# A change to a kernel

A Trainium2 kernel in raw Bass. Each change is traced through the code before it is run; then its result is given, and at the end why.

## The inputs

From the reference program:

~~~python
kernel_name = 'mk_cond_seq_d2_seqx_r8_d9d811'
~~~

The reference program's inputs, by name, type and shape:

~~~text
x: float32 [32, 32, 128]
cond_1024: float32 [32, 128]
L0_cond_w_ada: float32 [128, 768]
L0_cond_b_ada: float32 [768]
L0_cond_w_qkv: float32 [128, 384]
L0_cond_w_proj: float32 [128, 128]
L0_cond_b_proj: float32 [128]
L0_cond_w_mlp1: float32 [128, 512]
L0_cond_b_mlp1: float32 [512]
L0_cond_w_mlp2: float32 [512, 128]
L0_cond_b_mlp2: float32 [128]
L1_cond_Wq: float32 [128, 128]
L1_cond_bq: float32 [128]
L1_cond_Wk: float32 [128, 128]
L1_cond_bk: float32 [128]
L1_cond_Wv: float32 [128, 128]
L1_cond_bv: float32 [128]
L1_cond_Wo: float32 [128, 128]
L1_cond_bo: float32 [128]
L1_cond_W1: float32 [128, 256]
L1_cond_b1: float32 [256]
L1_cond_W2: float32 [256, 128]
L1_cond_b2: float32 [128]
L1_cond_Wada: float32 [128, 768]
L1_cond_bada: float32 [768]
~~~

## The kernel

This version passes the check below. Lines that stand in the diff are not repeated here, as marked.

~~~python
from contextlib import ExitStack
import numpy as np
import concourse.bass as bass
import concourse.mybir as mybir
F32 = mybir.dt.float32
ALU = mybir.AluOpType
ACT = mybir.ActivationFunctionType
AX_X = mybir.AxisListType.X
P = 128
BATCH, SEQ = 32, 32
HEADS, CH = 16, 8
SEQ_PER_TILE = P // SEQ
TILES = BATCH * SEQ // P
GROUPS = 4
HPG = HEADS // GROUPS
QUAD = 32
EPS = 1e-6
Q_LOW = P // CH
Q_HIGH = SEQ // Q_LOW
VW = CH + 1
FF = (4, 2)
GELU = (ACT.Gelu_apprx_tanh, ACT.Gelu)
SCORE_SCALE = (1.0 / CH, 1.0 / float(np.sqrt(np.float32(CH))))
CHUNKS = 2
CT = TILES // CHUNKS
CW = CT * P
CSEQ = CT * SEQ_PER_TILE
HALF = 2
HALVES = CT // HALF
COND0 = 0
MASK0 = COND0 + BATCH
IDENT0 = MASK0 + HPG
BIAS0 = IDENT0 + P
B_ADA = (BIAS0, BIAS0 + 6)
B_O = (BIAS0 + 12, BIAS0 + 13)
B_FF1 = (BIAS0 + 14, BIAS0 + 18)
B_FF2 = (BIAS0 + 20, BIAS0 + 21)
B_Q, B_K, B_V = BIAS0 + 22, BIAS0 + 23, BIAS0 + 24
VEC_COLS = BIAS0 + 25
W_ADA, W_Q, W_K, W_V = 0, 6 * P, 7 * P, 8 * P
W_O, W_FF1 = 9 * P, 10 * P
W_FF2 = tuple(W_FF1 + f * P for f in FF)
# ... lines 43 to 92 stand in the diff
    with ExitStack() as ctx:
        def sb(name, shape):
            return ctx.enter_context(nc.sbuf_tensor(name, shape, F32))
        def bank(name):
            return ctx.enter_context(nc.psum_tensor(name, [P, 512], F32))
        def sem(name):
            return ctx.enter_context(nc.semaphore(name))
        x_tok = sb("x_tok", [P, TILES, P])
        vec = sb("vec", [P, VEC_COLS])
        w = [sb("w0", [P, W_COLS[0]]), sb("w1", [P, W_COLS[1]])]
        e_cond = sb("e_cond", [P, BATCH])
        s_cond = sb("s_cond", [P, BATCH])
        ada = sb("ada", [P, 2, 6, BATCH])
        b_ada1 = sb("b_ada1", [P, 2, 6])
        bk_mask = sb("bk_mask", [P, HPG])
        half_neg = sb("half_neg", [P, CT])
        stats = sb("stats", [P, CHUNKS, CT, 6])
        mean_var = sb("mean_var", [P, CHUNKS, CT, 2])
        var_eps = sb("var_eps", [P, CHUNKS, CT])
        rstd = sb("rstd", [P, CHUNKS, CT])
        x_hat = sb("x_hat", [P, CHUNKS, CT, P])
        x_mod = sb("x_mod", [P, CHUNKS, CW])
        qT = sb("qT", [P, CHUNKS, CW])
        kT_mask = sb("kT_mask", [P, CHUNKS, HPG, CW])
        v_own = sb("v_own", [P, CHUNKS, CT, HEADS, SEQ_PER_TILE, VW])
        row_max = sb("row_max", [P, CHUNKS, GROUPS, CT * HPG])
        probs = sb("probs", [P, CHUNKS, GROUPS, CW])
        probs_T = sb("probs_T", [P, CHUNKS, GROUPS, CW])
        sum_inv = sb("sum_inv", [P, CHUNKS, HALVES, HALF * HEADS])
        att = sb("att", [P, CHUNKS, CW])
        att_T = sb("att_T", [P, CHUNKS, CW])
        att_rows = sb("att_rows", [P, CHUNKS, HEADS, CW // Q_LOW])
        gated = sb("gated", [P, CHUNKS, CW])
        hidden = sb("hidden", [P, CHUNKS, max(FF), CW])
        lin = [bank(f"lin{n}") for n in range(LIN_BANKS)]
        vecb = [bank(f"vecb{n}") for n in range(CHUNKS * VEC_BANKS)]
        scb = [bank(f"scb{n}") for n in range(SCORE_BANKS)]
        x_in = [sem(f"x_in{c}") for c in range(CHUNKS)]
        vec_in = sem("vec_in")
        w_first_in = [sem("w0_first_in"), sem("w1_first_in")]
        w_rest_in = [sem("w0_rest_in"), sem("w1_rest_in")]
        exp_cond = sem("exp_cond")
# ... lines 135 to 141 stand in the diff
        stats_done = sem("stats_done")
        aggr_done = sem("aggr_done")
        var_ready = sem("var_ready")
        rstd_ready = sem("rstd_ready")
        hat_ready = sem("hat_ready")
        mod_ready = sem("mod_ready")
        lin_ready = sem("lin_ready")
        lin_taken = sem("lin_taken")
        vec_ready = [sem(f"vec_ready{c}") for c in range(CHUNKS)]
        vec_taken = [sem(f"vec_taken{c}") for c in range(CHUNKS)]
        scores_ready = sem("scores_ready")
        scores_taken = sem("scores_taken")
        max_ready = sem("max_ready")
        probs_ready = sem("probs_ready")
# ... lines 156 to 162 stand in the diff
        out_done = sem("out_done")
        ident = vec[:, IDENT0:IDENT0 + P]
        def column(n):
            return vec[:, n:n + 1]
        def lin_bank(use):
            return lin[use % LIN_BANKS]
        def vec_bank(chunk, use):
            return vecb[VEC_BANKS * chunk + use % VEC_BANKS]
        def by_seq(ap):
            return ap.rearrange("p (s k) -> p s k", k=SEQ)
# ... lines 173 to 178 stand in the diff
            sp.dma_start(vec[:], vectors).then_inc(vec_in, 16)
            sp.dma_start(w[0][:, 0:W_FIRST], weights0[:, 0:W_FIRST]).then_inc(w_first_in[0], 16)
            for c in range(CHUNKS):
                sp.dma_start(x_tok[:, CT * c:CT * (c + 1), :],
                             x[:, CW * c:CW * (c + 1)].rearrange("p (t f) -> p t f", f=P)).then_inc(x_in[c], 16)
            sp.dma_start(w[0][:, W_FIRST:], weights0[:, W_FIRST:]).then_inc(w_rest_in[0], 16)
# ... lines 185 to 196 stand in the diff
        @block.gpsimd
        def _(pool):
            pool.memset(half_neg[:], -0.5).then_inc(exponent_ready, 1)
            for c in range(CHUNKS):
                pool.memset(v_own[:, c], 0.0).then_inc(v_zeroed, 1)
            pool.wait_ge(v_zeroed, CHUNKS)
            for b in range(SEQ_PER_TILE):
# ... lines 204 to 271 stand in the diff
            dve.tensor_scalar(bk_mask[:], vec[:, MASK0:MASK0 + HPG], column(B_K), None, ALU.mult).then_inc(consts_ready, 1)
            dve.tensor_copy(b_ada1[:].rearrange("p l n -> p (l n)"), vec[:, BIAS0:BIAS0 + 12]).then_inc(consts_ready, 1)
            dve.wait_ge(consts_ready, 2)
            dve.tensor_scalar(b_ada1[:, :, SCALE::3], b_ada1[:, :, SCALE::3], 1.0, None, ALU.add).then_inc(consts_ready, 1)
            dve.wait_ge(exp_cond, 1)
            dve.tensor_scalar(e_cond[:], e_cond[:], 1.0, None, ALU.add).then_inc(cond_step, 1)
            dve.wait_ge(cond_step, 1)
            dve.reciprocal(e_cond[:], e_cond[:]).then_inc(cond_step, 1)
# ... lines 280 to 393 stand in the diff
                    last = pe.matmul(dst[:, BATCH * n:BATCH * (n + 1)], w[layer][:, W_ADA + P * n:W_ADA + P * (n + 1)],
                                     s_cond[:], start=True, stop=True)
                last.then_inc(vec_ready[c], 1)
            def turn_tiles(dst, src, done):
# ... lines 398 to 436 stand in the diff
                            tile = HALF * half + t
                            q = slice(P * tile + SEQ * h, P * tile + SEQ * (h + 1))
# ... lines 439 to 476 stand in the diff
    a = {name: np.asarray(value) for name, value in inputs.items()}
    l0 = {k[8:]: v for k, v in a.items() if k.startswith("L0_cond_")}
    l1 = {k[8:]: v for k, v in a.items() if k.startswith("L1_cond_")}
    f32 = np.float32
    def columns(v):
        return v.reshape(-1, P).T
    def down(v):
        return v.reshape(-1, P, P).transpose(1, 0, 2).reshape(P, -1)
    masks = (np.arange(P)[:, None] // CH % HPG == np.arange(HPG)[None, :]).astype(f32)
    vectors = np.concatenate(
        [a["cond_1024"].T, masks, np.eye(P, dtype=f32), columns(l0["b_ada"]), columns(l1["bada"]),
         columns(l0["b_proj"]), columns(l1["bo"]), columns(l0["b_mlp1"]), columns(l1["b1"]),
         columns(l0["b_mlp2"]), columns(l1["b2"]), columns(l1["bq"]), columns(l1["bk"]), columns(l1["bv"])], axis=1)
    w_k, w_q, w_v = np.split(l0["w_qkv"], 3, axis=1)
    weights0 = np.concatenate([l0["w_ada"], w_q, w_k, w_v, l0["w_proj"], l0["w_mlp1"], down(l0["w_mlp2"])], axis=1)
    w_o1 = l1["Wo"].reshape(P // CH, CH, P).transpose(1, 0, 2).reshape(P, P)
    weights1 = np.concatenate([l1["Wada"], l1["Wq"], l1["Wk"], l1["Wv"], w_o1, l1["W1"], down(l1["W2"])], axis=1)
    arrays = {
        "x": np.ascontiguousarray(a["x"].reshape(TILES, P, P).transpose(1, 0, 2).reshape(P, -1)),
        "vectors": np.ascontiguousarray(vectors),
        "weights0": np.ascontiguousarray(weights0),
        "weights1": np.ascontiguousarray(weights1),
    }
    nc = bacc.Bacc("TRN2", target_bir_lowering=False, num_devices=1)
    args = [nc.dram_tensor(f"{name}_dram", v.shape, F32, kind="ExternalInput").ap() for name, v in arrays.items()]
    out = nc.dram_tensor("out_dram", (P, TILES * P), F32, kind="ExternalOutput").ap()
    scratch = nc.dram_tensor("scratch_dram", (CHUNKS, HEADS, CH, Q_LOW, CW // Q_LOW), F32, kind="Internal").ap()
    two_blocks(nc, *args, scratch, out)
    r = run_bass_kernel_spmd(nc, [{f"{name}_dram": v for name, v in arrays.items()}], core_ids=[0])
    y = r.results[0]["out_dram"]
    return np.asarray(y).reshape(P, TILES, P).transpose(1, 0, 2).reshape(BATCH, SEQ, P)
~~~

## The check

Each version is built for the chip and then run in the instruction-level simulator with its race detector on. The run must end, and the outputs must be finite and agree with the reference within bounds. A version can fail by a data race, a semaphore race, a deadlock, NaN or inf, wrong values, a read of memory that it has not written, or a refusal by the build. The simulator fills memory that was never written with NaN and refuses most reads of bytes that still belong to an earlier tile.

## Change 1, to the kernel above

~~~diff
--- before.py
+++ after.py
@@ -43,50 +43,108 @@
 W_COLS = tuple(W_FF2[n] + FF[n] * P for n in range(2))
 W_FIRST = 9 * P
 SHIFT, SCALE, GATE = 0, 1, 2
-def block_steps(layer, chunk):
-    def norm(part):
-        return [(("stat", layer, chunk, part), 1.0), (("hat", layer, chunk, part), 1.0),
-                (("mod", layer, chunk, part), 1.0)]
-    steps = norm(0) + [(("kqv", layer, chunk, 0), 2.0)]
-    if chunk == 0:
-        steps.insert(1, (("ada", layer, chunk, 0), 1.0))
-    for g in range(GROUPS):
-        steps.append((("scores", layer, chunk, g), 2.0))
-        if g:
-            steps.append((("turn", layer, chunk, g - 1), 1.0))
-    steps.append((("turn", layer, chunk, GROUPS - 1), 1.0))
-    steps += [(("pv", layer, chunk, h), 1.0) for h in range(HALVES)]
-    steps += [(("fold", layer, chunk, 0), FOLD_GAP[layer]), (("proj", layer, chunk, 0), 1.0), (("gate", layer, chunk, 0), 1.0), (("res", layer, chunk, 0), 1.0)]
-    steps += norm(1)
-    steps += [(("ff1", layer, chunk, f), 1.0) for f in range(FF[layer])]
-    steps += [(("ff2", layer, chunk, 0), 1.0), (("gate", layer, chunk, 1), 1.0), (("res", layer, chunk, 1), 1.0)]
+DUE = (
+    {
+        "cond": [2.1],
+        "ada": [4.2],
+        "stat": [0.0, 32.0],
+        "rstd": [1.5, 33.5],
+        "hat": [3.3, 35.0],
+        "turn_hat": [4.0, 36.0],
+        "mod": [5.0, 37.0],
+        "shift": [5.8, 38.0],
+        "k": [7.0],
+        "q": [8.0],
+        "v": [9.0],
+        "mask_k": [8.0],
+        "copy_q": [11.0],
+        "copy_v": [14.0],
+        "scores": [12.0, 13.5, 15.0, 16.5],
+        "max": [13.5, 15.0, 16.5, 18.0],
+        "sub": [13.9, 15.4, 16.9, 18.4],
+        "exp": [14.8, 16.3, 17.8, 19.3],
+        "turn": [15.5, 17.0, 18.5, 20.0],
+        "pv": [23.0, 24.5],
+        "norm": [24.5, 26.0],
+        "fold": [27.0],
+        "proj": [28.0],
+        "gate": [29.0, 47.0],
+        "turn_gate": [30.0, 48.0],
+        "res": [31.0, 49.0],
+        "ff1": [39.0, 40.0, 41.0, 42.0],
+        "gelu": [40.0, 41.0, 42.0, 43.0],
+        "ff2": [44.0],
+    },
+    {
+        "cond": [2.1],
+        "ada": [4.2],
+        "stat": [0.0, 32.0],
+        "rstd": [1.5, 33.5],
+        "hat": [3.3, 35.0],
+        "turn_hat": [4.0, 36.0],
+        "mod": [5.0, 37.0],
+        "shift": [5.8, 38.0],
+        "k": [7.0],
+        "q": [8.0],
+        "v": [9.0],
+        "mask_k": [8.0],
+        "copy_q": [11.0],
+        "copy_v": [14.0],
+        "scores": [12.0, 13.5, 15.0, 16.5],
+        "max": [13.5, 15.0, 16.5, 18.0],
+        "sub": [13.9, 15.4, 16.9, 18.4],
+        "exp": [14.8, 16.3, 17.8, 19.3],
+        "turn": [15.5, 17.0, 18.5, 20.0],
+        "pv": [23.0, 24.5],
+        "norm": [24.5, 26.0],
+        "fold": [27.0],
+        "proj": [32.0],
+        "gate": [33.0, 51.0],
+        "turn_gate": [34.0, 52.0],
+        "res": [35.0, 53.0],
+        "ff1": [43.0, 44.0],
+        "gelu": [44.0, 45.0],
+        "ff2": [48.0],
+    },
+)
+BLOCK = 50.0
+LAG = 18.0
+ONCE = ("cond", "ada")
+def schedule():
+    due = []
+    for chunk in range(CHUNKS):
+        for layer in range(2):
+            for kind, times in DUE[layer].items():
+                if kind not in ONCE or chunk == 0:
+                    due += [(at + BLOCK * layer + LAG * chunk, chunk, (kind, layer, chunk, part))
+                            for part, at in enumerate(times)]
+    steps = [step for _, _, step in sorted(due, key=lambda d: d[:2])]
+    in_written_order(steps, LIN_READER)
+    in_written_order(steps, {"scores": "max"})
+    in_written_order(steps, {"scores": "sub"})
     return steps
-FOLD_GAP = (1.0, 4.0)
-LAG = 18.0
-def schedule():
-    keyed = []
-    for chunk in range(CHUNKS):
-        at = LAG * chunk
-        for layer in range(2):
-            for step, weight in block_steps(layer, chunk):
-                keyed.append((at, chunk, step))
-                at += weight
-    return [step for _, _, step in sorted(keyed)]
+def in_written_order(steps, reader):
+    wanted = [(reader[s[0]],) + s[1:] for s in steps if s[0] in reader]
+    places = [i for i, s in enumerate(steps) if s[0] in reader.values()]
+    for place, step in zip(places, wanted):
+        steps[place] = step
+LIN_READER = {"k": "mask_k", "q": "copy_q", "v": "copy_v", "ff1": "gelu"}
 SCHEDULE = schedule()
-def nth(step):
-    return sum(s[0] == step[0] for s in SCHEDULE[:SCHEDULE.index(step) + 1])
-def lin_uses(step):
-    return {"kqv": 3, "ff1": 1}.get(step[0], 0)
-def vec_uses(step):
-    return {"ada": 1, "hat": 1, "pv": 1, "proj": 1, "gate": 1, "ff2": 1}.get(step[0], 0)
-def lin_before(step):
-    return sum(lin_uses(s) for s in SCHEDULE[:SCHEDULE.index(step)])
-def vec_before(step):
-    return sum(vec_uses(s) for s in SCHEDULE[:SCHEDULE.index(step)] if s[2] == step[2])
-def earlier(kind, layer, chunk, part):
+def nth(kind, layer, chunk, part=0):
+    at = SCHEDULE.index((kind, layer, chunk, part))
+    return sum(s[0] == kind for s in SCHEDULE[:at + 1])
+VEC_WRITERS = ("cond", "turn_hat", "pv", "proj", "turn_gate", "ff2")
+def lin_use(*writer):
+    return sum(s[0] in LIN_READER for s in SCHEDULE[:SCHEDULE.index(writer)])
+def vec_use(*writer):
+    return sum(s[0] in VEC_WRITERS and s[2] == writer[2] for s in SCHEDULE[:SCHEDULE.index(writer)])
+def taken(*writer):
+    return sum(s[0] in VEC_WRITERS and s[0] != "turn_gate" and s[2] == writer[2]
+               for s in SCHEDULE[:SCHEDULE.index(writer) + 1])
+def before(layer, part):
     if part:
-        return (kind, layer, chunk, 0)
-    return (kind, layer - 1, chunk, 1) if layer else None
+        return layer, 0
+    return (layer - 1, 1) if layer else None
 LIN_BANKS, SCORE_BANKS = 2, 2
 VEC_BANKS = 4 // CHUNKS
 def two_blocks(nc, x, vectors, weights0, weights1, scratch, out):
@@ -135,7 +193,6 @@
         cond_step = sem("cond_step")
         cond_ready = sem("cond_ready")
         consts_ready = sem("consts_ready")
-        ada_ready = sem("ada_ready")
         exponent_ready = sem("exponent_ready")
         v_zeroed = sem("v_zeroed")
         v_ones = sem("v_ones")
@@ -156,7 +213,7 @@
         probs_turned = sem("probs_turned")
         inv_ready = sem("inv_ready")
         att_turned = sem("att_turned")
-        att_folded = sem("att_folded")
+        att_biased = sem("att_biased")
         att_sent = [sem(f"att_sent{c}") for c in range(CHUNKS)]
         att_back = [sem(f"att_back{c}") for c in range(CHUNKS)]
         x_updated = sem("x_updated")
@@ -173,6 +230,10 @@
         def ada_of(layer, which, chunk):
             v = ada[:, layer, which, CSEQ * chunk:CSEQ * (chunk + 1)]
             return v.unsqueeze(2).broadcast_to([P, CSEQ, SEQ])
+        def run(parts):
+            for kind, layer, chunk, part in SCHEDULE:
+                if kind in parts:
+                    parts[kind](layer, chunk, part)
         block = ctx.enter_context(nc.Block())
         @block.sync
         def _(sp):
@@ -185,12 +246,12 @@
             sp.dma_start(w[1][:, 0:W_FIRST], weights1[:, 0:W_FIRST]).then_inc(w_first_in[1], 16)
             sp.dma_start(w[1][:, W_FIRST:], weights1[:, W_FIRST:]).then_inc(w_rest_in[1], 16)
             for c in range(CHUNKS):
-                sp.wait_ge(att_folded, nth(("fold", 1, c, 0)))
+                sp.wait_ge(att_biased, sum(s[0] == "fold" and s[1] == 1 for s in SCHEDULE[:SCHEDULE.index(("fold", 1, c, 0)) + 1]))
                 sp.dma_start(scratch[c].rearrange("h c l n -> (h c) (l n)"), att_T[:, c]).then_inc(att_sent[c], 16)
                 sp.wait_ge(att_sent[c], 16)
                 sp.dma_start(att_rows[:, c], scratch[c].rearrange("h c l n -> (c l) h n")).then_inc(att_back[c], 16)
             for c in range(CHUNKS):
-                sp.wait_ge(x_updated, nth(("res", 1, c, 1)))
+                sp.wait_ge(x_updated, nth("res", 1, c, 1))
                 sp.dma_start(out[:, CW * c:CW * (c + 1)],
                              x_tok[:, CT * c:CT * (c + 1), :].rearrange("p t f -> p (t f)")).then_inc(out_done, 16)
             sp.wait_ge(out_done, 16 * CHUNKS)
@@ -204,68 +265,64 @@
                 rows = slice(QUAD * b, QUAD * (b + 1))
                 pool.memset(v_own[rows, :, :, :, b, CH:VW], 1.0).then_inc(v_ones, 1)
                 pool.wait_ge(v_ones, b + 1)
-            def stat(step, layer, c, part):
-                pool.wait_ge(var_ready, nth(step))
+            def rstd_power(layer, c, part):
+                pool.wait_ge(var_ready, nth("stat", layer, c, part))
                 pool.wait_ge(exponent_ready, 1)
-                if earlier("hat", layer, c, part):
-                    pool.wait_ge(hat_ready, nth(earlier("hat", layer, c, part)))
+                if before(layer, part):
+                    lb, pb = before(layer, part)
+                    pool.wait_ge(hat_ready, nth("hat", lb, c, pb))
                 pool.tensor_tensor(rstd[:, c], var_eps[:, c], half_neg[:], ALU.pow).then_inc(rstd_ready, 1)
-            def mod(step, layer, c, part):
-                pool.wait_ge(vec_taken[c], vec_before(("hat", layer, c, part)) + 1)
+            def shift(layer, c, part):
+                pool.wait_ge(vec_taken[c], taken("turn_hat", layer, c, part))
                 pool.tensor_tensor(by_seq(x_mod[:, c]), by_seq(x_mod[:, c]), ada_of(layer, 3 * part + SHIFT, c),
                                    ALU.add).then_inc(mod_ready, 1)
-            for step in SCHEDULE:
-                if step[0] == "stat":
-                    stat(step, *step[1:])
-                if step[0] == "mod":
-                    mod(step, *step[1:])
+            run({"rstd": rstd_power, "shift": shift})
         @block.scalar
         def _(act):
             act.wait_ge(vec_in, 16)
             act.activation(e_cond[:], vec[:, COND0:COND0 + BATCH], ACT.Exp, scale=-1.0).then_inc(exp_cond, 1)
             act.wait_ge(consts_ready, 2)
-            def kqv(step, layer, c, _):
-                use = lin_before(step)
+            def mask_k(layer, c, _):
+                use = lin_use("k", layer, c, 0)
                 act.wait_ge(lin_ready, use + 1)
                 if layer:
-                    act.wait_ge(scores_ready, nth(("scores", layer - 1, c, GROUPS - 1)))
+                    act.wait_ge(scores_ready, nth("scores", layer - 1, c, GROUPS - 1))
                 for h in range(HPG):
-                    bias = bk_mask[:, h:h + 1] if layer else 0.0
                     last = act.activation(kT_mask[:, c, h], lin_bank(use)[:, 0:CW], ACT.Identity,
-                                          scale=column(MASK0 + h), bias=bias)
+                                          scale=column(MASK0 + h), bias=bk_mask[:, h:h + 1] if layer else 0.0)
                 last.then_inc(lin_taken, 1)
-                act.wait_ge(lin_ready, use + 2)
-                act.activation(qT[:, c], lin_bank(use + 1)[:, 0:CW], ACT.Identity,
+            def copy_q(layer, c, _):
+                use = lin_use("q", layer, c, 0)
+                act.wait_ge(lin_ready, use + 1)
+                if layer:
+                    act.wait_ge(scores_ready, nth("scores", layer - 1, c, GROUPS - 1))
+                act.activation(qT[:, c], lin_bank(use)[:, 0:CW], ACT.Identity,
                                bias=column(B_Q) if layer else 0.0).then_inc(lin_taken, 1)
-                act.wait_ge(lin_ready, use + 3)
-                if layer:
-                    act.wait_ge(vec_ready[c], vec_before(("pv", layer - 1, c, HALVES - 1)) + 1)
+            def copy_v(layer, c, _):
+                use = lin_use("v", layer, c, 0)
+                act.wait_ge(lin_ready, use + 1)
+                if layer:
+                    act.wait_ge(vec_ready[c], vec_use("pv", layer - 1, c, HALVES - 1) + 1)
                 else:
                     act.wait_ge(v_ones, SEQ_PER_TILE)
                 for b in range(SEQ_PER_TILE):
                     rows = slice(QUAD * b, QUAD * (b + 1))
                     last = act.activation(v_own[rows, c, :, :, b, 0:CH].rearrange("p t h c -> p (t h) c"),
-                                          lin_bank(use + 2)[rows, 0:CW].rearrange("p (n c) -> p n c", c=CH),
+                                          lin_bank(use)[rows, 0:CW].rearrange("p (n c) -> p n c", c=CH),
                                           ACT.Identity)
                 last.then_inc(lin_taken, 1)
-            def scores(step, layer, c, g):
-                act.wait_ge(scores_taken, nth(step))
+            def exp(layer, c, g):
+                act.wait_ge(scores_taken, nth("sub", layer, c, g))
                 act.activation(probs[:, c, g], probs[:, c, g], ACT.Exp,
                                scale=SCORE_SCALE[layer]).then_inc(probs_ready, 1)
-            def ff1(step, layer, c, f):
-                use = lin_before(step)
+            def gelu(layer, c, f):
+                use = lin_use("ff1", layer, c, f)
                 act.wait_ge(lin_ready, use + 1)
                 if layer:
-                    act.wait_ge(vec_ready[c], vec_before(("ff2", layer - 1, c, 0)) + 1)
+                    act.wait_ge(vec_ready[c], vec_use("ff2", layer - 1, c, 0) + 1)
                 act.activation(hidden[:, c, f], lin_bank(use)[:, 0:CW], GELU[layer],
                                bias=column(B_FF1[layer] + f)).then_inc(lin_taken, 1)
-            for step in SCHEDULE:
-                if step[0] == "kqv":
-                    kqv(step, *step[1:])
-                if step[0] == "scores":
-                    scores(step, *step[1:])
-                if step[0] == "ff1":
-                    ff1(step, *step[1:])
+            run({"mask_k": mask_k, "copy_q": copy_q, "copy_v": copy_v, "exp": exp, "gelu": gelu})
         @block.vector
         def _(dve):
             dve.wait_ge(vec_in, 16)
@@ -280,114 +337,116 @@
             dve.wait_ge(cond_step, 2)
             dve.tensor_tensor(s_cond[:], e_cond[:], vec[:, COND0:COND0 + BATCH], ALU.mult).then_inc(cond_ready, 1)
             dve.wait_ge(consts_ready, 3)
-            def ada_vectors(step, layer, c, _):
-                use = vec_before(step)
-                src = vec_bank(c, use)
+            def ada_vectors(layer, c, _):
+                use = vec_use("cond", layer, c, 0)
                 dve.wait_ge(vec_ready[c], use + 1)
-                dve.tensor_tensor(ada[:, layer], src[:, 0:6 * BATCH].rearrange("p (n b) -> p n b", b=BATCH),
+                dve.tensor_tensor(ada[:, layer], vec_bank(c, use)[:, 0:6 * BATCH].rearrange("p (n b) -> p n b", b=BATCH),
                                   b_ada1[:, layer].unsqueeze(2).broadcast_to([P, 6, BATCH]),
-                                  ALU.add).then_inc(ada_ready, 1)
-                dve.wait_ge(ada_ready, layer + 1)
-                dve.sem_inc(vec_taken[c], 1)
-            def stat(step, layer, c, part):
-                if earlier("res", layer, c, part):
-                    dve.wait_ge(x_updated, nth(earlier("res", layer, c, part)))
+                                  ALU.add).then_inc(vec_taken[c], 1)
+            def stat(layer, c, part):
+                if before(layer, part):
+                    lb, pb = before(layer, part)
+                    dve.wait_ge(x_updated, nth("res", lb, c, pb))
                 else:
                     dve.wait_ge(x_in[c], 16)
+                n = nth("stat", layer, c, part)
                 for t in range(CT):
                     dve.bn_stats(stats[:, c, t], x_tok[:, CT * c + t]).then_inc(stats_done, 1)
-                dve.wait_ge(stats_done, CT * nth(step))
+                dve.wait_ge(stats_done, CT * n)
                 for t in range(CT):
                     dve.bn_aggr(mean_var[:, c, t], stats[:, c, t]).then_inc(aggr_done, 1)
-                dve.wait_ge(aggr_done, CT * nth(step))
+                dve.wait_ge(aggr_done, CT * n)
                 dve.tensor_scalar(var_eps[:, c], mean_var[:, c, :, 1], EPS, None, ALU.add).then_inc(var_ready, 1)
-            def hat(step, layer, c, part):
-                dve.wait_ge(rstd_ready, nth(("stat", layer, c, part)))
-                if earlier("hat", layer, c, part):
-                    dve.wait_ge(vec_ready[c], vec_before(earlier("hat", layer, c, part)) + 1)
+            def hat(layer, c, part):
+                dve.wait_ge(rstd_ready, nth("rstd", layer, c, part))
+                if before(layer, part):
+                    lb, pb = before(layer, part)
+                    dve.wait_ge(vec_ready[c], vec_use("turn_hat", lb, c, pb) + 1)
                 for t in range(CT):
                     last = dve.tensor_scalar(x_hat[:, c, t], x_tok[:, CT * c + t], mean_var[:, c, t, 0:1],
                                              rstd[:, c, t:t + 1], ALU.subtract, ALU.mult)
                 last.then_inc(hat_ready, 1)
-            def mod(step, layer, c, part):
-                use = vec_before(("hat", layer, c, part))
+            def mod(layer, c, part):
+                use = vec_use("turn_hat", layer, c, part)
                 dve.wait_ge(vec_ready[c], use + 1)
-                dve.wait_ge(ada_ready, layer + 1)
+                dve.wait_ge(vec_taken[0], taken("cond", layer, 0, 0))
                 if part:
-                    dve.wait_ge(lin_ready, lin_before(("kqv", layer, c, 0)) + 3)
+                    dve.wait_ge(lin_ready, lin_use("v", layer, c, 0) + 1)
                 elif layer:
-                    dve.wait_ge(lin_ready, lin_before(("ff1", layer - 1, c, FF[layer - 1] - 1)) + 1)
+                    dve.wait_ge(lin_ready, lin_use("ff1", layer - 1, c, FF[layer - 1] - 1) + 1)
                 dve.tensor_tensor(by_seq(x_mod[:, c]), by_seq(vec_bank(c, use)[:, 0:CW]),
                                   ada_of(layer, 3 * part + SCALE, c), ALU.mult).then_inc(vec_taken[c], 1)
-            def scores(step, layer, c, g):
-                n = nth(step)
-                src = scb[(n - 1) % SCORE_BANKS][:, 0:CW].rearrange("p (n k) -> p n k", k=SEQ)
-                dve.wait_ge(scores_ready, n)
-                dve.tensor_reduce(row_max[:, c, g], src, AX_X, ALU.max).then_inc(max_ready, 1)
-                dve.wait_ge(max_ready, n)
-                dve.tensor_tensor(probs[:, c, g].rearrange("p (n k) -> p n k", k=SEQ), src,
+            def score_columns(layer, c, g):
+                bank = scb[(nth("scores", layer, c, g) - 1) % SCORE_BANKS]
+                return bank[:, 0:CW].rearrange("p (n k) -> p n k", k=SEQ)
+            def row_maximum(layer, c, g):
+                dve.wait_ge(scores_ready, nth("scores", layer, c, g))
+                dve.tensor_reduce(row_max[:, c, g], score_columns(layer, c, g), AX_X, ALU.max).then_inc(max_ready, 1)
+            def subtract(layer, c, g):
+                dve.wait_ge(max_ready, nth("max", layer, c, g))
+                dve.tensor_tensor(probs[:, c, g].rearrange("p (n k) -> p n k", k=SEQ), score_columns(layer, c, g),
                                   row_max[:, c, g].unsqueeze(2).broadcast_to([P, CT * HPG, SEQ]),
                                   ALU.subtract).then_inc(scores_taken, 1)
-            def turn(step, layer, c, g):
-                dve.wait_ge(probs_ready, nth(("scores", layer, c, g)))
-                if layer:
-                    dve.wait_ge(vec_ready[c], vec_before(("pv", layer - 1, c, HALVES - 1)) + 1)
+            def turn(layer, c, g):
+                dve.wait_ge(probs_ready, nth("exp", layer, c, g))
+                if layer:
+                    dve.wait_ge(vec_ready[c], vec_use("pv", layer - 1, c, HALVES - 1) + 1)
                 dve.transpose(probs_T[:, c, g], probs[:, c, g]).then_inc(probs_turned, 1)
-            def pv(step, layer, c, half):
-                use = vec_before(step)
+            def norm(layer, c, half):
+                use = vec_use("pv", layer, c, half)
                 src = vec_bank(c, use)[:, 0:HALF * HEADS * VW].rearrange("p (n w) -> p n w", w=VW)
                 dve.wait_ge(vec_ready[c], use + 1)
                 dve.reciprocal(sum_inv[:, c, half], src[:, :, CH]).then_inc(inv_ready, 1)
-                dve.wait_ge(inv_ready, nth(step))
+                dve.wait_ge(inv_ready, nth("norm", layer, c, half))
                 dst = att[:, c, HALF * P * half:HALF * P * (half + 1)].rearrange("p (n w) -> p n w", w=CH)
                 dve.tensor_tensor(dst, src[:, :, 0:CH],
                                   sum_inv[:, c, half].unsqueeze(2).broadcast_to([P, HALF * HEADS, CH]),
                                   ALU.mult).then_inc(vec_taken[c], 1)
-            def fold(step, layer, c, _):
-                dve.wait_ge(vec_taken[c], vec_before(step))
-                if layer:
-                    dve.wait_ge(vec_ready[c], vec_before(("proj", layer - 1, c, 0)) + 1)
-                    src = att_T[:, c].rearrange("p (l s e) -> p s e l", l=Q_LOW, e=Q_HIGH)
-                    dve.transpose(src, att[:, c]).then_inc(att_turned, 1)
-                    dve.wait_ge(att_turned, nth(step))
-                    dve.tensor_scalar(att_T[:, c], att_T[:, c], column(B_V), None, ALU.add).then_inc(att_folded, 1)
+            def fold(layer, c, _):
+                dve.wait_ge(vec_taken[c], taken("pv", layer, c, HALVES - 1))
+                if layer:
+                    dve.wait_ge(vec_ready[c], vec_use("proj", layer - 1, c, 0) + 1)
+                    dst = att_T[:, c].rearrange("p (l s e) -> p s e l", l=Q_LOW, e=Q_HIGH)
+                    dve.transpose(dst, att[:, c]).then_inc(att_turned, 1)
+                    dve.wait_ge(att_turned, nth("fold", layer, c))
+                    dve.tensor_scalar(att_T[:, c], att_T[:, c], column(B_V), None, ALU.add).then_inc(att_biased, 1)
                 else:
                     dve.transpose(att_T[:, c], att[:, c]).then_inc(att_turned, 1)
-                    dve.wait_ge(att_turned, nth(step))
-                    dve.sem_inc(att_folded, 1)
-            def gate(step, layer, c, part):
-                use = vec_before(("ff2" if part else "proj", layer, c, 0))
+            def gate(layer, c, part):
+                use = vec_use("ff2" if part else "proj", layer, c, 0)
                 dve.wait_ge(vec_ready[c], use + 1)
-                bias = column(B_FF2[layer] if part else B_O[layer])
-                if earlier("gate", layer, c, part):
-                    dve.wait_ge(vec_ready[c], vec_before(earlier("gate", layer, c, part)) + 1)
-                dve.scalar_tensor_tensor(by_seq(gated[:, c]), by_seq(vec_bank(c, use)[:, 0:CW]), bias,
+                if before(layer, part):
+                    lb, pb = before(layer, part)
+                    dve.wait_ge(vec_ready[c], vec_use("turn_gate", lb, c, pb) + 1)
+                dve.scalar_tensor_tensor(by_seq(gated[:, c]), by_seq(vec_bank(c, use)[:, 0:CW]),
+                                         column((B_FF2 if part else B_O)[layer]),
                                          ada_of(layer, 3 * part + GATE, c), ALU.add,
                                          ALU.mult).then_inc(vec_taken[c], 1)
-            def res(step, layer, c, part):
-                use = vec_before(("gate", layer, c, part))
+            def res(layer, c, part):
+                use = vec_use("turn_gate", layer, c, part)
                 dve.wait_ge(vec_ready[c], use + 1)
                 tokens = x_tok[:, CT * c:CT * (c + 1)].rearrange("p t f -> p (t f)")
                 dve.tensor_tensor(tokens, tokens, vec_bank(c, use)[:, 0:CW], ALU.add).then_inc(x_updated, 1)
-                dve.wait_ge(x_updated, nth(step))
-                dve.sem_inc(vec_taken[c], 1)
-            parts = {"ada": ada_vectors, "stat": stat, "hat": hat, "mod": mod, "scores": scores, "turn": turn,
-                     "pv": pv, "fold": fold, "gate": gate, "res": res}
-            for step in SCHEDULE:
-                if step[0] in parts:
-                    parts[step[0]](step, *step[1:])
+            run({"ada": ada_vectors, "stat": stat, "hat": hat, "mod": mod, "max": row_maximum, "sub": subtract,
+                 "turn": turn, "norm": norm, "fold": fold, "gate": gate, "res": res})
         @block.tensor
         def _(pe):
-            def free_bank(c, use):
+            def free_vec(writer):
+                c, use = writer[2], vec_use(*writer)
                 if use >= VEC_BANKS:
-                    pe.wait_ge(vec_taken[c], use - VEC_BANKS + 1)
+                    mine = [s for s in SCHEDULE if s[0] in VEC_WRITERS and s[2] == c]
+                    held = mine[use - VEC_BANKS]
+                    if held[0] == "turn_gate":
+                        pe.wait_ge(x_updated, nth("res", *held[1:]))
+                    else:
+                        pe.wait_ge(vec_taken[c], taken(*held))
                 return vec_bank(c, use)
             def free_lin(use):
                 if use >= LIN_BANKS:
                     pe.wait_ge(lin_taken, use - LIN_BANKS + 1)
                 return lin_bank(use)
-            def ada_vectors(step, layer, c, _):
-                dst = free_bank(c, vec_before(step))
+            def ada_product(layer, c, _):
+                dst = free_vec(("cond", layer, c, 0))
                 pe.wait_ge(cond_ready, 1)
                 pe.wait_ge(w_first_in[layer], 16)
                 for n in range(6):
@@ -398,39 +457,45 @@
                 for t in range(CT):
                     last = pe.transpose(dst[:, P * t:P * (t + 1)], src(t), ident)
                 last.then_inc(done, 1)
-            def hat(step, layer, c, part):
+            def turn_hat(layer, c, part):
+                dst = free_vec(("turn_hat", layer, c, part))
                 pe.wait_ge(vec_in, 16)
-                pe.wait_ge(hat_ready, nth(step))
-                turn_tiles(free_bank(c, vec_before(step)), lambda t: x_hat[:, c, t], vec_ready[c])
-            def kqv(step, layer, c, _):
-                use = lin_before(step)
-                pe.wait_ge(mod_ready, nth(("mod", layer, c, 0)))
+                pe.wait_ge(hat_ready, nth("hat", layer, c, part))
+                turn_tiles(dst, lambda t: x_hat[:, c, t], vec_ready[c])
+            def feature_major(kind, at):
+                def product(layer, c, _):
+                    dst = free_lin(lin_use(kind, layer, c, 0))
+                    pe.wait_ge(mod_ready, nth("shift", layer, c, 0))
+                    pe.wait_ge(w_first_in[layer], 16)
+                    pe.matmul(dst[:, 0:CW], w[layer][:, at:at + P], x_mod[:, c], start=True, stop=True).then_inc(lin_ready, 1)
+                return product
+            def v_product(layer, c, _):
+                dst = free_lin(lin_use("v", layer, c, 0))
+                pe.wait_ge(mod_ready, nth("shift", layer, c, 0))
                 pe.wait_ge(w_first_in[layer], 16)
-                for n, at in ((0, W_K), (1, W_Q)):
-                    pe.matmul(free_lin(use + n)[:, 0:CW], w[layer][:, at:at + P], x_mod[:, c],
-                              start=True, stop=True).then_inc(lin_ready, 1)
-                dst = free_lin(use + 2)
                 for t in range(CT):
                     last = pe.matmul(dst[:, P * t:P * (t + 1)], x_mod[:, c, P * t:P * (t + 1)],
                                      w[layer][:, W_V:W_V + P], start=True, stop=True)
                 last.then_inc(lin_ready, 1)
-            def scores(step, layer, c, g):
-                n = nth(step)
-                pe.wait_ge(lin_taken, lin_before(("kqv", layer, c, 0)) + 2)
+            def scores(layer, c, g):
+                n = nth("scores", layer, c, g)
+                pe.wait_ge(lin_taken, lin_use("k", layer, c, 0) + 1)
+                pe.wait_ge(lin_taken, lin_use("q", layer, c, 0) + 1)
                 if n > SCORE_BANKS:
                     pe.wait_ge(scores_taken, n - SCORE_BANKS)
+                bank = scb[(n - 1) % SCORE_BANKS]
                 rows = slice(QUAD * g, QUAD * (g + 1))
                 for t in range(CT):
                     for b in range(SEQ_PER_TILE):
                         seq = slice(P * t + SEQ * b, P * t + SEQ * (b + 1))
-                        last = pe.matmul(scb[(n - 1) % SCORE_BANKS][QUAD * b:QUAD * (b + 1), P * t:P * (t + 1)],
-                                         qT[rows, c, seq], kT_mask[rows, c, :, seq], start=True, stop=True)
+                        last = pe.matmul(bank[QUAD * b:QUAD * (b + 1), P * t:P * (t + 1)], qT[rows, c, seq],
+                                         kT_mask[rows, c, :, seq], start=True, stop=True)
                 last.then_inc(scores_ready, 1)
-            def pv(step, layer, c, half):
-                pe.wait_ge(probs_turned, nth(("turn", layer, c, GROUPS - 1)))
-                pe.wait_ge(lin_taken, lin_before(("kqv", layer, c, 0)) + 3)
-                dst = free_bank(c, vec_before(step))[:, 0:HALF * HEADS * VW].rearrange(
+            def pv(layer, c, half):
+                dst = free_vec(("pv", layer, c, half))[:, 0:HALF * HEADS * VW].rearrange(
                     "p (t b h w) -> p t b h w", t=HALF, b=SEQ_PER_TILE, w=VW)
+                pe.wait_ge(probs_turned, nth("turn", layer, c, GROUPS - 1))
+                pe.wait_ge(lin_taken, lin_use("v", layer, c, 0) + 1)
                 for t in range(HALF):
                     for h in range(HPG):
                         for g in range(GROUPS):
@@ -439,38 +504,36 @@
                             last = pe.matmul(dst[QUAD * g:QUAD * (g + 1), t, :, h, :], probs_T[:, c, g, q],
                                              v_own[:, c, tile, HPG * g + h], start=True, stop=True)
                 last.then_inc(vec_ready[c], 1)
-            def proj(step, layer, c, _):
+            def proj(layer, c, _):
+                dst = free_vec(("proj", layer, c, 0))
                 pe.wait_ge(w_rest_in[layer], 16)
                 if layer:
                     pe.wait_ge(att_back[c], 16)
                     src = att_rows[:, c].rearrange("p h (s e) -> p s h e", e=Q_HIGH)
                 else:
-                    pe.wait_ge(att_folded, nth(("fold", layer, c, 0)))
+                    pe.wait_ge(att_turned, nth("fold", layer, c))
                     src = att_T[:, c]
-                pe.matmul(free_bank(c, vec_before(step))[:, 0:CW], w[layer][:, W_O:W_O + P], src,
-                          start=True, stop=True).then_inc(vec_ready[c], 1)
-            def gate(step, layer, c, part):
-                source = ("ff2" if part else "proj", layer, c, 0)
-                pe.wait_ge(vec_taken[c], vec_before(source) + 1)
-                turn_tiles(free_bank(c, vec_before(step)), lambda t: gated[:, c, P * t:P * (t + 1)], vec_ready[c])
-            def ff1(step, layer, c, f):
-                pe.wait_ge(mod_ready, nth(("mod", layer, c, 1)))
+                pe.matmul(dst[:, 0:CW], w[layer][:, W_O:W_O + P], src, start=True, stop=True).then_inc(vec_ready[c], 1)
+            def turn_gate(layer, c, part):
+                dst = free_vec(("turn_gate", layer, c, part))
+                pe.wait_ge(vec_taken[c], taken("ff2" if part else "proj", layer, c, 0))
+                turn_tiles(dst, lambda t: gated[:, c, P * t:P * (t + 1)], vec_ready[c])
+            def ff1(layer, c, f):
+                dst = free_lin(lin_use("ff1", layer, c, f))
+                pe.wait_ge(mod_ready, nth("shift", layer, c, 1))
                 at = W_FF1 + P * f
-                pe.matmul(free_lin(lin_before(step))[:, 0:CW], w[layer][:, at:at + P], x_mod[:, c],
-                          start=True, stop=True).then_inc(lin_ready, 1)
-            def ff2(step, layer, c, _):
-                dst = free_bank(c, vec_before(step))
+                pe.matmul(dst[:, 0:CW], w[layer][:, at:at + P], x_mod[:, c], start=True, stop=True).then_inc(lin_ready, 1)
+            def ff2(layer, c, _):
+                dst = free_vec(("ff2", layer, c, 0))
                 for f in range(FF[layer]):
-                    pe.wait_ge(lin_taken, lin_before(("ff1", layer, c, f)) + 1)
+                    pe.wait_ge(lin_taken, lin_use("ff1", layer, c, f) + 1)
                     at = W_FF2[layer] + P * f
                     last = pe.matmul(dst[:, 0:CW], w[layer][:, at:at + P], hidden[:, c, f],
                                      start=f == 0, stop=f == FF[layer] - 1)
                 last.then_inc(vec_ready[c], 1)
-            parts = {"ada": ada_vectors, "hat": hat, "kqv": kqv, "scores": scores, "pv": pv, "proj": proj,
-                     "gate": gate, "ff1": ff1, "ff2": ff2}
-            for step in SCHEDULE:
-                if step[0] in parts:
-                    parts[step[0]](step, *step[1:])
+            run({"cond": ada_product, "turn_hat": turn_hat, "k": feature_major("k", W_K), "q": feature_major("q", W_Q),
+                 "v": v_product, "scores": scores, "pv": pv, "proj": proj, "turn_gate": turn_gate, "ff1": ff1,
+                 "ff2": ff2})
 def kernel(**inputs):
     import concourse.bacc as bacc
     from concourse.bass_utils import run_bass_kernel_spmd
~~~

### Trace

1. Hunks in order:
   - Host schedule: `block_steps` becomes the `DUE` tables, `in_written_order`, `nth`, `lin_use`, `vec_use`, `taken` and `before`.
   - Semaphores: `ada_ready` goes, and `att_folded` becomes `att_biased`.
   - `run` is new. The SP waits are recounted.
   - Pool: `rstd_power`, `shift`.
   - ACT: `kqv` splits into `mask_k`, `copy_q`, `copy_v`; `exp` and `gelu` are renamed.
   - DVE: `scores` splits into `row_maximum` and `subtract`; three `sem_inc` go.
   - PE: `free_vec`, separate k, q and v products, `turn_hat`, `turn_gate`. Buffers and shapes stay.

2. Constants: TILES=8, CT=4, CW=512, HALVES=2, two vec banks per chunk, two lin banks, two score banks. The table lengths fit: four `scores`, two `pv`, `ff1` of four and two. Block starts are c0l0 0, c1l0 18, c0l1 50, c1l1 68. Every kind has a function in one `run` dictionary, and `LIN_READER` is defined before `SCHEDULE = schedule()`. The name checks close.

3. Lin order. The i-th reader must serve the i-th writer, since `lin_taken` is only a count.
   - c0l0 writers k7 q8 v9 are uses 0,1,2, with readers at 8, 11, 14.
   - c1l0 writers at 25,26,27 are uses 3,4,5, with readers at 26, 29, 32.
   - `ff1` c0l0 at 39..42 is uses 6..9, with `gelu` at 40..43.
   - The overlap is at 57..60: k(1,0)=10, ff1(0,1,0)=11, q=12, ff1 part 1=13, v=14, ff1 part 2=15, ff1 part 3=16.
   - Reader places are 58(c0), 58(c1), 59, 60, 61(c0), 61(c1), 64. After `in_written_order(steps, LIN_READER)` they hold mask_k, gelu0, copy_q, gelu1, copy_v, gelu2, gelu3. Counts and banks match.

4. Does that reordering make a cycle? gelu3 moves to 64, while `ff2` of (0,1) stands at 62 on PE and waits for `lin_use("ff1", layer, c, f) + 1`, that is 17. ACT at places 58 to 64 needs lin uses 10 to 16, issued by PE at 57 to 60. The next `exp` is at 64.8, behind gelu3. ff1 part 2 (use 15) waits for 14, and reader 13 needs only writer 13. ff1 part 3 waits for 15, and reader 14 is copy_v, needing v at 59 and an old `pv`. No cycle.

5. The last lin uses (k 75, q 76, v 77, then ff1 93,94 and 111,112) do not interleave. `v` at 77 waits for mask_k at 76.

6. Score banks. Scores at 12, 13.5, 15, 16.5; max at 13.5, 15, 16.5, 18; sub at 13.9, 15.4, 16.9, 18.4. Score 3 waits `scores_taken` 1, and score 4 waits 2. `subtract` waits `max_ready`, so the reduce result has landed, and only it frees the bank. Groups start at 12, 30, 62, 80 and do not mix. copy_v at 14 precedes `exp` at 14.8, and copy_q at 11 precedes scores at 12.

7. Vec banks, chunk 0: cond0, turn_hat1, pv2, pv3, proj4, turn_gate5, turn_hat6, ff2 7, turn_gate8, cond9, turn_hat10, pv11, pv12, and so on. DVE increments `vec_taken[0]` in order ada 4.2, mod 5, norm 24.5, norm 26, gate 29, mod 37, gate 47, ada 54.2, mod 55. That is the writer order without turn_gate, which is what `taken` counts. Use 7 reuses bank 1 from turn_gate5 and waits `x_updated` at `nth("res", 0, 0, 0)` = 1. Use 10 waits for res(0,0,1) at 49, count 2; the tie with chunk 1 sorts chunk 0 first. So the removed `sem_inc` after `res` is replaced.

8. Chunk 1 has no cond: turn_hat0, pv1, pv2, proj3, turn_gate4, turn_hat5, ff2 6, turn_gate7, turn_hat8, pv9. ff2 6 waits for res(0,1,0), third in `x_updated`. pv9 waits for res(0,1,1). The middle of the table is consistent.

9. `ada_ready` removed: who orders `ada` before `mod`? `dve.wait_ge(vec_taken[0], taken("cond", layer, 0, 0))` is 1 for layer 0. For layer 1 the earlier non-turn_gate writers number 7, so it is 8, and ada(1) is the eighth increment. Chunk 1 uses the same semaphore at 23 and 73. Pool's `shift` waits for a mod increment on its own chunk, and that mod had waited for ada. `gate` follows mod in the DVE stream. Closed.

10. Could `fold` lose a wait? Layer 0 `proj` now waits `att_turned >= nth("fold", 0, c)`; folds stand at 27, 45, 77, 95, all incrementing `att_turned`, so counts 1 and 2 are right. SP waits `att_biased` at 1 and 2, counting layer 1 folds only. `fold` itself waits `taken("pv", layer, c, 1)`, which covers both norms, and in layer 1 the earlier proj read before rewriting `att_T`.

11. Reuse of SBUF:
    - `x_hat` waits the previous turn_hat; `rstd` waits the previous hat; `x_mod` waits v, the last of three, or the last ff1.
    - `qT` and `kT_mask` wait layer 0 scores, with `copy_q` having its own wait. `v_own` and `probs_T` wait the previous pv.
    - `hidden` waits the previous ff2, and `gated` the previous turn_gate.
    - `probs` and `row_max` rewritten in layer 1: turn → `probs_turned` → pv → norm puts the old accesses behind DVE waits.
    - `x_tok`: the wait after `res` went, but `stat` waits `x_updated` for that res, and output DMA waits `nth("res", 1, c, 1)`.
    - `mean_var`: the old hat precedes hat_ready, turn, and later res, which stat awaits.

12. Other forward waits: stat 0, rstd 1.5, hat 3.3, turn_hat 4, mod 5, shift 5.8, k 7 all rise. cond 2.1 precedes ada 4.2. pv 23 follows turn 20. In layer 1, fold 77 precedes proj 82, and SP can serve chunk 0 before it waits for fold(1,1). No engine waits on a later step of its own queue.

13. PSUM collisions: PE's writes to a bank start only after the count of the finished reader, and readers wait for PE's engine-attached increments, which the Trainium skill's PSUM page gives as completion signals. Each shared count but `out_done`, which SP waits for in full, comes from one compute engine in queue order, matching the skill's strict FIFO for ACT and DVE and its in-order matmul completion. Pool's chunks touch disjoint buffers, and `mod_ready` rises per completed instruction.

14. New operands: none; instructions keep their shapes and memories, and no space grows. Riskiest is the interleaved lin use at 57..64, closed by `in_written_order(steps, LIN_READER)`, and the turn_gate bank release, closed by `pe.wait_ge(x_updated, nth("res", *held[1:]))`. No fault was found, so the forecast is a pass.

Verdict before the run: it passes the check (chance of passing: 92 in 100).

### Result

The version deadlocked.

~~~text
DeadlockException: Deadlock detected!
simulate(): machine quiescent with 25 timeline(s) still parked — deadlock:
  core 0 I-122: parked on SemWait { wait: SyncWait { sync_type: semaphore, id: 116, ant_name: Some("var_ready"), wait_mode: sem_ge_imm, wait_value: Some(7), wait_reg: None }, receive_overhead_ns: 8 }
  core 0 I-1320: parked on SemWait { wait: SyncWait { sync_type: semaphore, id: 124, ant_name: Some("vec_taken0"), wait_mode: sem_ge_imm, wait_value: Some(12), wait_reg: None }, receive_overhead_ns: 29 }
  core 0 I-236: parked on SemWait { wait: SyncWait { sync_type: semaphore, id: 127, ant_name: Some("scores_taken"), wait_mode: sem_ge_imm, wait_value: Some(14), wait_reg: None }, receive_overhead_ns: 8 }
  core 0 I-531: parked on SemWait { wait: SyncWait { sync_type: semaphore, id: 138, ant_name: Some("x_updated"), wait_mode: sem_ge_imm, wait_value: Some(5), wait_reg: None }, receive_overhead_ns: 7 }
[cut]
~~~

## Trying a fix

The printed part of the message, which is cut, shows waits for `x_updated` 5, `var_ready` 7, `vec_taken0` 12 and `scores_taken` 14. Residual updates stand at 31, 49, 49, 67 and 85, so count 5 is `res` (1,0,0). In DVE's own queue `stat` (1,0,1) stands at 82, ahead of it, and waits for that count. DVE parks, so Pool lacks the seventh `var_ready`, PE's `turn_gate` lacks the `gate` at 83, and ACT's `exp` lacks the `sub` at 83.4. The change moved layer 1's `proj` to `res` later by 4 but left `"stat": [0.0, 32.0]` there as in layer 0. A repair must put the second norm after `res`. Moving all six norm times by 4 does so, keeps the gap for `proj`, and meets `ff1` at 43.

~~~diff
--- before.py
+++ after.py
@@ -79,10 +79,10 @@
         "cond": [2.1],
         "ada": [4.2],
-        "stat": [0.0, 32.0],
-        "rstd": [1.5, 33.5],
-        "hat": [3.3, 35.0],
-        "turn_hat": [4.0, 36.0],
-        "mod": [5.0, 37.0],
-        "shift": [5.8, 38.0],
+        "stat": [0.0, 36.0],
+        "rstd": [1.5, 37.5],
+        "hat": [3.3, 39.0],
+        "turn_hat": [4.0, 40.0],
+        "mod": [5.0, 41.0],
+        "shift": [5.8, 42.0],
         "k": [7.0],
         "q": [8.0],
~~~

For chunk 0 the steps become `res` 85, `stat` 86, `rstd` 87.5, `hat` 89, `turn_hat` 90, `mod` 91, `shift` 92, `ff1` 93; chunk 1 follows 18 later. Every wait then points to an earlier step, and the writer and reader orders within each chunk stay as they were. The norm now falls among chunk 1's turns and `pv`, whose producers also stand earlier. The remaining risk is a race or a late wait that the deadlock hid. Chance of passing: 91 in 100.

The patched version passed the check.

The pass confirms that the six layer 1 times were enough; the patched version was not run on a chip. It cures the fault: no wait goes, and only steps move. No part of the change is given up. The forecast's "Every wait then points to an earlier step" is false: `ff2` (0,1,0) at 62 waits for `lin_taken` 17 from the gelu placed at 64. That is harmless, since ACT needs no PE step behind that `ff2` in order to reach and finish this gelu. The "later by 4" of the try is a comparison with layer 0's table: the old `FOLD_GAP` already gave layer 1 a longer gap, of 4.0 against 1.0. No further place needs mending.

## Why change 1 failed

An engine that waits on a count must not have the increment that completes it behind the wait in its own queue. The rule comes from the code, with the Trainium skill's strict FIFO for VectorE. Before the change `FOLD_GAP` was a weight added up within the block, so stat always followed res. A chip would hang as well (not run).

The trace in hindsight. Step 12 is false: "No engine waits on a later step of its own queue." It compared cond, stat to k, pv and fold to proj, and never set the second stat of layer 1 against its first res. Step 11 quoted the very wait, "`stat` waits `x_updated` for that res", as protection for `x_tok` without asking where that res stands in the queue. In layer 0 the res at 31 precedes the stat at 32, so the check had to be made for layer 1 on its own. Reading the two printed rows 32.0 and 35.0 side by side would have shown it. Step 14's "No fault was found" falls with step 12. The bank and counter figures of steps 3, 7 and 8 hold on recount.

To carry over. When accumulated schedule weights are replaced by fixed times per step, check for each layer and part that every producer stands before its waiter where both are on the same in-order engine queue, and that waits between queues close no cycle, above all where one layer has a longer gap than the other.
